# A change to a kernel

A Trainium2 kernel in raw Bass. Each change is traced through the code before it is run; then its result is given, and at the end why.

## The inputs

From the reference program:

~~~python
kernel_name = 'mk_seq_postln_d1_jaxref_r8_39df27'
_drawn_inputs = setup_inputs
def setup_inputs(seed: int=0):
    np.random.seed(seed)
    _w = jnp.asarray
    def _L0_attn_setup():
        import jax, jax.numpy as jnp
        import numpy as np
        D_MODEL = 128
        NUM_HEADS = 16
        D_K = D_MODEL // NUM_HEADS
        ROPE_THETA = 10000.0
        def _apply_rope(t):
            S, dk = (t.shape[-2], t.shape[-1])
            inv_freq = 1.0 / ROPE_THETA ** (jnp.arange(0, dk, 2) / dk)
            angles = jnp.outer(jnp.arange(S), inv_freq)
            cos = jnp.repeat(jnp.cos(angles), 2, axis=-1).astype(t.dtype)
            sin = jnp.repeat(jnp.sin(angles), 2, axis=-1).astype(t.dtype)
            t_even = t[..., 0::2]
            t_odd = t[..., 1::2]
            t_rot = jnp.stack([-t_odd, t_even], axis=-1).reshape(t.shape)
            return t * cos + t_rot * sin
        key = jax.random.key(seed)
        kx, kq, kk, kv, ko = jax.random.split(key, 5)
        B, S = (4, 256)
        std = (2.0 / (D_MODEL + D_MODEL)) ** 0.5
        def w(k):
            return jax.random.truncated_normal(k, -3.0, 3.0, (D_MODEL, D_MODEL), jnp.float32) * std
        return {'x': jax.random.normal(kx, (B, S, D_MODEL), jnp.float32), 'Wq': w(kq), 'Wk': w(kk), 'Wv': w(kv), 'Wo': w(ko)}
    _L0_attn_in = _L0_attn_setup()
    def _L0_ffn_setup():
        import jax, jax.numpy as jnp
        import numpy as np
        B, S, H, E, F = (2, 256, 128, 8, 512)
        key = jax.random.key(seed)
        k1, k2, k3, k4 = jax.random.split(key, 4)
        h = jax.random.normal(k1, (B, S, H), dtype=jnp.float32)
        Wr = jax.random.normal(k2, (H, E), dtype=jnp.float32) / np.sqrt(H)
        W1 = jax.random.normal(k3, (E, H, F), dtype=jnp.float32) / np.sqrt(H)
        W2 = jax.random.normal(k4, (E, F, H), dtype=jnp.float32) / np.sqrt(F)
        return {'h': h, 'Wr': Wr, 'W1': W1, 'W2': W2}
    _L0_ffn_in = _L0_ffn_setup()
    _d = {'L0_attn_x': _L0_attn_in['x'], 'L0_attn_Wq': _L0_attn_in['Wq'], 'L0_attn_Wk': _L0_attn_in['Wk'], 'L0_attn_Wv': _L0_attn_in['Wv'], 'L0_attn_Wo': _L0_attn_in['Wo'], 'L0_ffn_Wr': _L0_ffn_in['Wr'], 'L0_ffn_W1': _L0_ffn_in['W1'], 'L0_ffn_W2': _L0_ffn_in['W2']}
    _x0 = _d['L0_attn_x']
    _d['L0_attn_x'] = jax.random.normal(jax.random.fold_in(jax.random.key(seed), 1), (4, 1024, 128), dtype=_x0.dtype)
    del _x0
    return _d
def setup_inputs(seed=0):
    import zlib
    import numpy as np
    out = dict(_drawn_inputs(seed))
    spreads = {}
    factors = {}
    for name, (base, spread) in spreads.items():
        noise = np.random.default_rng([zlib.crc32(name.encode()), seed]).standard_normal(out[name].shape)
        drawn = base * np.exp(spread * noise) if base else spread * noise
        out[name] = jnp.asarray(drawn.astype(out[name].dtype))
    for name, factor in factors.items():
        out[name] = (out[name] * factor).astype(out[name].dtype)
    return out
~~~

## The kernel

This version passes the check below. Parts that the changes do not touch are left out, as marked.

~~~python
from contextlib import ExitStack
import numpy as np
import concourse.bass as bass
from concourse import mybir
F32 = mybir.dt.float32
BF16 = mybir.dt.bfloat16
U32 = mybir.dt.uint32
ALU = mybir.AluOpType
ACT = mybir.ActivationFunctionType
AX = mybir.AxisListType
P = 128
D = 128
H = 16
DK = D // H
G = 4
NG = H // G
NEG = -3.0e38
EPS = 1e-5
SHIFT_AT = 96
SLOTS = 3
# ... lines 21 to 39 left out
M_ITEMS = max_items()
NE, NM = len(E_ITEMS), len(M_ITEMS)
M_HALF = sum(1 for m in M_ITEMS if m[0] == 0)
# ... lines 43 to 45 left out
PV_LAST = [max(n for n, e in enumerate(E_ITEMS) if e[:2] == g) for g in PV_GROUPS]
# ... lines 47 to 55 stand in the diff
    e_work = [0 if e < start + late else (512 - max(0, P * j - 512 * half)) * len(heads)
              for e, (half, j, heads) in enumerate(E_ITEMS[:stop])]
    m_work = [P * (M_ITEMS[m][1] + 1) * len(M_ITEMS[m][2]) + M_FIXED for _, _, m in maxima]
    steps, n = [], 0
# ... lines 60 to 70 left out
    before = {} if first else {2: [("C", *unit_before(db, g), 1)], 4: [("N", *unit_before(db, g), 1)]}
# ... lines 72 to 77 left out
        for e, steps in plan.items():
# ... lines 79 to 86 left out
def ending(db):
    one = lambda kind, m=0: (kind, db, 0, m)
    ln = [one("L", i) for i in range(LN_STEPS)]
    choice = [one("R", i) for i in range(CHOICE_STEPS)]
    rank = [one("K", i) for i in range(RANK_STEPS)]
# ... lines 92 to 98 stand in the diff
    return [("V", 1, g, 0) for g in units]
def numbered(steps):
    out, n = [], 0
    steps = steps + [("D", 0, 0, i) for i in range(-sum(x[0] in IN_SLOT for x in steps) % SLOTS)]
    for step in steps:
# ... lines 104 to 112 left out
def units_0_1():
    end0, end1 = ending(0)
    own = {6: [("SK", 1, 3, 0)], 8: laid(3)}
    return (frame(1, 0, maxima_of(1, 1), merge(output_steps(1, 0, False), end0, own))
            + frame(1, 1, maxima_of(1, 2), merge(output_steps(1, 1, False), end1)))
# ... lines 118 to 133 stand in the diff
def steps_of_batch(last):
    if not last:
        return numbered([("X", 1, 0, 0)] + units_2_3(False) + units_0_1())
    one = lambda kind, m=0: (kind, 0, 0, m)
# ... lines 138 to 141 left out
def build(nc, x, Wq, Wk, Wv, Wo, Wr, W1, W2, cos, sin, out):
    B, S, _ = x.shape
    E, _, F = W1.shape
    NT = S // P
    FC = F // P
    T = B * NT
# ... lines 148 to 153 stand in the diff
    body, n_body = steps_of_batch(False)
# ... lines 155 to 157 left out
    with ctx:
        def sb(name, shape, dt=F32):
            return ctx.enter_context(nc.sbuf_tensor(name, shape, dt))
        def sem(name):
            return ctx.enter_context(nc.semaphore(name))
        slot = [ctx.enter_context(nc.psum_tensor(f"slot{i}", [P, 2, 512], F32)) for i in range(SLOTS)]
        opsum = [ctx.enter_context(nc.psum_tensor(f"opsum{i}", [P, 512], F32)) for i in range(2)]
        ident = sb("ident", [P, P])
        identb = sb("identb", [P, P], BF16)
        maskb = sb("maskb", [P, P], BF16)
# ... lines 168 to 190 stand in the diff
        wq, wk, wv, wo = (sb(n, [P, D]) for n in ("wq", "wk", "wv", "wo"))
        wqr, wkr = sb("wqr", [P, D]), sb("wkr", [P, D])
# ... lines 193 to 202 stand in the diff
        negm = sb("negm", [P, 2, 2, 16])
# ... lines 204 to 208 left out
        rsum = sb("rsum", [P, 2, 4, G])
# ... lines 210 to 224 stand in the diff
        x_rest_in = sem("x_rest_in")
        ident_done = sem("ident_done")
        keys_zeroed = sem("keys_zeroed")
        zeroed = [sem(f"zeroed{g}") for g in range(NG)]
        w_in = sem("w_in")
        consts = sem("consts")
# ... lines 231 to 233 left out
        vaug_done = sem("vaug_done")
        split_chain = sem("split_chain")
# ... lines 236 to 243 left out
        dve_recip = sem("dve_recip")
# ... lines 245 to 255 stand in the diff
        x1_done = sem("x1_done")
        wr_in = sem("wr_in")
        we_in = sem("we_in")
        spare_in = sem("spare_in")
        rt_chain = sem("rt_chain")
        rt_exp = sem("rt_exp")
        rows_done = sem("rows_done")
# ... lines 263 to 269 stand in the diff
            do(-1, before)
            with eng.Fori(0, B - 1) as b:
# ... lines 272 to 285 left out
        def tokens(b):
            return slice(NT * b, NT * b + NT) if isinstance(b, int) else bass.ds(b * NT, NT)
        def bc(s_):
            return s_.unsqueeze(2).to_broadcast([P, s_.shape[1], D])
        def norm_squares(pool, k, y, sq):
            pool.wait_ge(dve_chain, 4 * k + 3)
            nc.gpsimd.tensor_tensor(sq, y, y, ALU.mult).then_inc(ln_sq, 1)
# ... lines 293 to 295 left out
        def layer_norm(dve, k, y, sq, m):
            v = nc.vector
            if 1 <= m <= 2:
                dve.wait_ge(dve_chain, 4 * k + m)
            if m == 0:
                v.tensor_reduce(stat[:, 0, :], y, AX.X, ALU.add).then_inc(dve_chain, 1)
            elif m == 1:
                v.tensor_scalar(stat[:, 1, :], stat[:, 0, :], 1.0 / D, None, ALU.mult).then_inc(dve_chain, 1)
            elif m == 2:
                v.tensor_tensor(y, y, bc(stat[:, 1, :]), ALU.subtract).then_inc(dve_chain, 1)
            elif m == 3:
                dve.wait_ge(ln_sq, k + 1)
                v.tensor_reduce(stat[:, 2, :], sq, AX.X, ALU.add).then_inc(dve_chain, 1)
            elif m == 4:
                dve.wait_ge(dve_chain, 4 * k + 4)
                v.tensor_scalar(stat[:, 0, :], stat[:, 2, :], 1.0 / D, EPS, ALU.mult, ALU.add).then_inc(ln_var, 1)
            else:
                dve.wait_ge(ln_pow, k + 1)
        def split_step(eng, ops, bb, which, m):
# ... lines 315 to 323 stand in the diff
        @block.sync
        def _(sp):
            xv = x.rearrange("b (t p) d -> p (b t) d", p=P)
            sp.dma_start(xall[:, 0:NT, :], xv[:, 0:NT, :]).then_inc(x_in, 16)
            for dst, src in ((wq, Wq), (wk, Wk), (wv, Wv), (wo, Wo), (cosT, cos), (sinT, sin)):
                sp.dma_start(dst[:, :], src).then_inc(w_in, 16)
# ... lines 330 to 348 left out
            def shift_rows(u, g, half):
                sp.wait_ge(mparts_done, 2 * u + half + 1)
                for part in range(3):
                    sp.dma_start(stq[g][SHIFT_AT + part:SHIFT_AT + part + 1, half, :, :],
                                 mparts[:, half, part, :]).then_inc(mrow_in[half], 16)
# ... lines 354 to 360 stand in the diff
                        store_parts(b + db, m)
                    if kind == "SK":
                        if steps is before:
                            sp.wait_ge(zeroed[g], 2)
                        else:
                            sp.wait_ge(pv_done, 1 + NPV * (NG * b + g + 1))
# ... lines 367 to 371 left out
        def _(pe):
# ... lines 373 to 393 left out
            def fill(b, steps, kind, db, g, m, n):
# ... lines 395 to 454 left out
                elif kind == "AT":
                    taken(pe, b, steps, "N", 0, NG - 1, 1)
                    for t in range(NT):
                        mm = nc.tensor.transpose(at(t), attn[:, t, :], ident[:, :])
# ... lines 459 to 465 stand in the diff
                    for t in range(NT):
                        mm = nc.tensor.matmul(ps[:, 0, E * t:E * t + E], attnT[:, P * t:P * t + P], wr[:, :],
# ... lines 468 to 506 left out
        def _(act):
            act.sem_inc(osb_done, 2)
            def section(b, steps):
                for kind, db, g, m, n in steps:
# ... lines 511 to 530 left out
                    if kind == "C":
                        act.wait_ge(pv_done, 1 + NPV * (NG * (b + db) + g) + (NPV if m else 4))
# ... lines 533 to 543 stand in the diff
            sections(act, section)
        @block.vector
        def _(dve):
# ... lines 547 to 559 left out
            def section(b, steps):
                for kind, db, g, m, n in steps:
# ... lines 562 to 612 left out
                    if kind == "O":
                        dve.wait_ge(filled[s], used + 1)
                        nc.vector.tensor_tensor(res, ps[:, :, :].rearrange("p a (c d) -> p (a c) d", d=D),
                                                xall[:, tokens(b), :], ALU.add).then_inc(left[s], 1)
                    if kind == "L":
                        if m == 0:
                            taken(dve, b, steps, "O", 0, 0, 0)
# ... lines 620 to 626 stand in the diff
                                              ).then_inc(left[s], 1)
                    if kind == "R":
# ... lines 629 to 631 left out
# ... lines 632 to 638 stand in the diff
                                              ps[:, 0, 0:2 * NT * E]).then_inc(left[s], 1)
                    if kind == "K":
                        if m == 0:
                            taken(dve, b, steps, "CT", 0, 0, 0)
# ... lines 643 to 648 stand in the diff
                        dve.sem_inc(left[s], 1)
            def settled():
                dve.sem_inc(dve_settled, 1)
# ... lines 652 to 655 left out
# ... lines 656 to 662 stand in the diff
                    ins = v.tensor_reduce(rs[:, 0, :], cut, AX.X, ALU.max)
                elif m == 1:
                    ins = v.tensor_tensor(cut, cut, over_experts(rs[:, 0, :]), ALU.subtract)
# ... lines 666 to 680 left out
                elif m in (9, 15):
                    ins = v.tensor_tensor(cut if m == 9 else tmp, over_tiles(rev[:, :]), over_experts(rs[:, 3, :]),
                                          ALU.is_equal)
                elif m == 10:
                    ins = v.scalar_tensor_tensor(g, cut, -2.0, g, ALU.mult, ALU.add)
# ... lines 686 to 699 stand in the diff
                cut, ex, g, cand, tmp = (x[:, :, :] for x in rt)
                dve.wait_ge(rt_chain, RT * b + CHOICE_STEPS + m)
                if m < NT:
                    ins = v.tensor_tensor(run[:, m + 1, :], run[:, m, :], before_it[:, 1, m, :], ALU.add)
# ... lines 704 to 707 left out
                elif m == 10:
                    ins = v.tensor_tensor(cand, g, over_tiles(first_rows[:, :]), ALU.add)
                elif m == 11:
                    ins = v.tensor_tensor(ex, cand, cut, ALU.mult)
# ... lines 712 to 721 stand in the diff
                done = [0]
                def step(ins):
                    done[0] += 1
                    ins.then_inc(table_done, 1)
                    dve.wait_ge(table_done, done[0])
# ... lines 727 to 729 left out
                end = tbl[:, 2, 0:E + 1]
                shift = tbl[:, 3, 0:E]
# ... lines 732 to 738 stand in the diff
                step(v.tensor_tensor(begun, deep(share, T), wide(tile_no[:, 0:T], E), ALU.is_gt))
                step(v.tensor_reduce(n_tiles, begun, AX.X, ALU.add))
                step(v.memset(end[:, 0:1], 0.0))
# ... lines 742 to 752 stand in the diff
                step(v.tensor_tensor(over_tiles_of, is_over, wide(n_tiles, NTILES), ALU.mult))
                step(v.tensor_reduce(tiles_over, over_tiles_of, AX.X, ALU.add))
# ... lines 755 to 769 left out
        def _(pool):
# ... lines 771 to 778 left out
            nc.gpsimd.memset(maskb[:, :], 0.0).then_inc(consts, 1)
            pool.wait_ge(consts, 1)
            nc.gpsimd.affine_select(out=maskb[:, :], in_=maskb[:, :], compare_op=ALU.is_ge, fill=NEG, base=0,
                                    pattern=[[-1, P]], channel_multiplier=1).then_inc(consts, 1)
# ... lines 783 to 797 stand in the diff
                                    ).then_inc(consts, 1)
# ... lines 799 to 805 stand in the diff
            def settled():
                pool.sem_inc(pool_settled, 1)
# ... lines 808 to 824 left out
            def section(b, steps):
                for kind, db, g, m, n in steps:
# ... lines 827 to 840 left out
                    if kind == "E" and DIAGONAL[m]:
# ... lines 842 to 851 left out
                        nc.gpsimd.affine_select(out=v, in_=v, compare_op=ALU.is_ge, fill=0.0, base=0,
                                                pattern=pattern, channel_multiplier=-1).then_inc(masked, 1)
# ... lines 854 to 857 left out
                    if kind == "S":
# ... lines 859 to 867 stand in the diff
                        pool.sem_inc(x1_free, 1)
# ... lines 869 to 872 left out
# ... lines 873 to 1039 stand in the diff
    inv = (1.0 / 10000.0 ** (np.arange(0, DK, 2, dtype=np.float32) / np.float32(DK))).astype(np.float32)
    angles = np.outer(np.arange(S, dtype=np.float32), inv).astype(np.float32)
# ... lines 1042 to 1044 left out
def kernel(**inputs):
# ... lines 1046 to 1048 left out
    B, S, _ = inputs["L0_attn_x"].shape
# ... lines 1050 to 1059 left out
~~~

## The check

Each version is built for the chip and then run in the instruction-level simulator with its race detector on. The run must end, and the outputs must be finite and agree with the reference within bounds. A version can fail by a data race, a semaphore race, a deadlock, NaN or inf, wrong values, a read of memory that it has not written, or a refusal by the build. The simulator fills memory that was never written with NaN and refuses most reads of bytes that still belong to an earlier tile.

## Change 1, to the kernel above

~~~diff
--- before.py
+++ after.py
@@ -47,9 +47,9 @@
 GROUP_OF = [PV_GROUPS.index(e[:2]) for e in E_ITEMS]
 NPV = len(PV_GROUPS)
 IN_SLOT = ("E", "M", "MT", "N", "P", "AT", "O", "XT", "LG", "CT", "D")
-LEAD = 4
+LEAD = 7
 M_FIXED = 120
-LN_STEPS, CHOICE_STEPS, RANK_STEPS = 6, 23, 16
+LN_STEPS, CHOICE_STEPS, RANK_STEPS = 6, 24, 16
 def maxima_of(db, g):
     return [(db, g, m) for m in range(NM)]
 def frame(db, g, maxima, extra, start=0, stop=NE, late=0):
@@ -92,7 +92,7 @@
     scatter = [one("S", t) for t in range(8)]
     frame0 = {5: [one("AT")], 7: [one("O")], 8: ln[0:3], 11: ln[3:5], 13: ln[5:6], 14: [one("XT")], 15: [one("LG")]}
     frame0 = merge(frame0, {16 + i: choice[4 * i:4 * i + 4] for i in range(4)})
-    frame1 = {0: choice[16:20], 1: choice[20:23], 2: [one("CT")], 18: [one("F")]}
+    frame1 = {0: choice[16:20], 1: choice[20:24], 2: [one("CT")], 18: [one("F")]}
     frame1 = merge(frame1, {3 + i: rank[3 * i:3 * i + 3] for i in range(6)}, {9 + t: [scatter[t]] for t in range(8)})
     return frame0, frame1
 def laid(*units):
@@ -118,16 +118,13 @@
 def steps_before():
     steps = [("P", 1, 0, m) for m in range(3)] + [("G", 1, 0, i) for i in range(5)] + [("SQ", 1, 0, 0)]
     steps += [("P", 1, 0, 3), ("P", 1, 0, 4)] + [("G", 1, 1, i) for i in range(5)] + [("SQ", 1, 0, 1)]
-    steps += [("SK", 1, 0, 0), ("P", 1, 0, 5)] + laid(*range(NG))
+    steps += [("SK", 1, g, 0) for g in range(NG)] + [("P", 1, 0, 5)] + laid(*range(NG))
     for n, item in enumerate(maxima_of(1, 0)[:M_HALF + LEAD]):
         steps += maximum(*item)
-        if n == M_HALF:
-            steps += [("SK", 1, 1, 0)]
     extra = output_steps(1, 0, True)
     steps += frame(1, 0, maxima_of(1, 0)[M_HALF + LEAD:], extra, stop=E_HALF)
     for item in maxima_of(1, 1)[:LEAD]:
         steps += maximum(*item)
-    steps += [("SK", 1, 2, 0), ("SK", 1, 3, 0)]
     steps += frame(1, 0, maxima_of(1, 1)[LEAD:], extra, start=E_HALF)
     steps += frame(1, 1, maxima_of(1, 2), output_steps(1, 1, False))
     return numbered(steps)
@@ -148,6 +145,7 @@
     NTILES = 2 * T + E
     REGION = (T + 1) * P
     RT, RT_CNT = CHOICE_STEPS + RANK_STEPS, 17
+    DW = D + 2
     SCALE = float(DK) ** -0.5
     assert S == 1024 and D == P and F == 512 and E == 8
     before, n_before = steps_before()
@@ -168,23 +166,20 @@
         before_b = sb("before_b", [P, P], BF16)
         onesb = sb("onesb", [P, P], BF16)
         neg_half = sb("neg_half", [P, NT])
-        zeros = sb("zeros", [P, D])
+        blank = sb("blank", [P, NTILES - 2 * T + E, DW])
         counts = sb("counts", [P, NTILES], mybir.dt.int32)
         first_rows = sb("first_rows", [P, E])
         rev = sb("rev", [P, E])
+        y_row = sb("y_row", [P, 2, NT], mybir.dt.int32)
         tile_no = sb("tile_no", [P, NTILES])
         xall = sb("xall", [P, T, D])
         w1s = sb("w1s", [P, E, F])
         wr = sb("wr", [P, E])
-        chosen = sb("chosen", [P, 2, T, E])
-        gates = sb("gates", [P, 2, T])
-        row_f = sb("row_f", [P, 2, T])
-        y_row = sb("y_row", [P, 2, T], U32)
         run = sb("run", [P, NT + 1, E])
         stat = sb("stat", [P, 4, NT])
         tinfo = sb("tinfo", [P, 3, NTILES], mybir.dt.int32)
-        x_rows = nc.dram_tensor("x_rows", ((E + 1) * REGION, D), F32).ap()
-        y_rows = nc.dram_tensor("y_rows", (NTILES * P, D), F32).ap()
+        x_rows = nc.dram_tensor("x_rows", ((E + 1) * REGION, DW), F32).ap()
+        y_rows = nc.dram_tensor("y_rows", ((NTILES + E) * P, D), F32).ap()
         attention = ctx.enter_context(ExitStack())
         def sb(name, shape, dt=F32):
             return attention.enter_context(nc.sbuf_tensor(name, shape, dt))
@@ -193,10 +188,12 @@
         cosT, sinT = sb("cosT", [P, S]), sb("sinT", [P, S])
         xT = sb("xT", [P, S])
         tcos, tsin = sb("tcos", [P, S]), sb("tsin", [P, S])
-        rope = sb("rope", [P, S])
+        wide_rope = sb("wide_rope", [P, NT * DW])
+        rope = wide_rope[:, 0:S]
         rest = sb("rest", [P, S])
         parts = sb("parts", [P, 2, 3, S], BF16)
         vraw = sb("vraw", [P, NT, D])
+        xnext = vraw
         vaug = [sb(f"vaug{g}", [P, NT, G, 32]) for g in range(NG)]
         stq = [sb(f"stq{g}", [P, 2, G, 512], BF16) for g in range(NG)]
         stk = [sb(f"stk{g}", [P, G, S], BF16) for g in range(NG)]
@@ -210,15 +207,16 @@
         attn = sb("attn", [P, NT, D])
         attnT = tcos
         res = rest[:, :].rearrange("p (t d) -> p t d", t=NT)
-        sq = rope[:, :].rearrange("p (t d) -> p t d", t=NT)
+        sq = rope.rearrange("p (t d) -> p t d", t=NT)
         rt = [sb(f"rt{i}", [P, NT, E]) for i in range(5)]
         cntb = sb("cntb", [P, NT, E], BF16)
         before_it = sb("before_it", [P, 2, NT, E])
         rs = sb("rs", [P, 4, NT])
+        row_f = sb("row_f", [P, 2, NT])
         tbl = sb("tbl", [P, 8, NTILES])
-        x1 = sb("x1", [P, NT, D])
+        x1 = (sb("x1", [P, NT, DW]), wide_rope[:, :].rearrange("p (t d) -> p t d", t=NT))
+        y_of = sb("y_of", [P, 2, NT])
         xr = sb("xr", [P, 2, NT], U32)
-        xnext = sb("xnext", [P, NT, D])
         q_dram = nc.dram_tensor("q_dram", (B, H, 3, DK, S), BF16).ap()
         k_dram = nc.dram_tensor("k_dram", (B, H, 5, DK, S), BF16).ap()
         x_in = sem("x_in")
@@ -245,11 +243,13 @@
         max_chain = sem("max_chain")
         pool_settled = sem("pool_settled")
         dve_settled = sem("dve_settled")
+        act_settled = sem("act_settled")
         xnow_done = sem("xnow_done")
         xnext_done = sem("xnext_done")
         ln_sq = sem("ln_sq")
         ln_var = sem("ln_var")
         ln_pow = sem("ln_pow")
+        x1_twin = sem("x1_twin")
         x1_kept = sem("x1_kept")
         x1_free = sem("x1_free")
         run_zero = sem("run_zero")
@@ -263,7 +263,7 @@
         scattered = sem("scattered")
         table_done = sem("table_done")
         out_done = sem("out_done")
-        N_CONSTS = 13 + 2 * NG
+        N_CONSTS = 16 + 2 * NG
         phase = ctx.enter_context(ExitStack())
         block = phase.enter_context(nc.Block())
         def sections(eng, do):
@@ -315,9 +315,9 @@
             if m:
                 eng.wait_ge(split_chain, 5 * (2 * bb + which) + m)
             if m == 0:
-                ops.tensor_tensor(rope[:, :], tcos[:, :], tsin[:, :], ALU.add).then_inc(split_chain, 1)
+                ops.tensor_tensor(rope, tcos[:, :], tsin[:, :], ALU.add).then_inc(split_chain, 1)
             elif m == 2:
-                ops.tensor_tensor(rest[:, :], rope[:, :], parts[:, which, 0, :], ALU.subtract).then_inc(split_chain, 1)
+                ops.tensor_tensor(rest[:, :], rope, parts[:, which, 0, :], ALU.subtract).then_inc(split_chain, 1)
             else:
                 ops.tensor_tensor(parts[:, which, 2, :], rest[:, :], parts[:, which, 1, :], ALU.subtract
                                   ).then_inc(split_chain, 1)
@@ -354,7 +354,7 @@
             for t in range(NTILES - 2 * T):
                 if t == 0:
                     sp.wait_ge(consts, N_CONSTS)
-                sp.dma_start(x_rows[E * REGION + P * t:E * REGION + P * (t + 1), :], zeros[:, :]).then_inc(spare_in, 16)
+                sp.dma_start(x_rows[E * REGION + P * t:E * REGION + P * (t + 1), :], blank[:, E + t, :]).then_inc(spare_in, 16)
             def section(b, steps):
                 for kind, db, g, m, n in steps:
                     if kind == "SQ":
@@ -459,7 +459,7 @@
                 elif kind == "XT":
                     pe.wait_ge(x1_done, b + 1)
                     for t in range(NT):
-                        mm = nc.tensor.transpose(at(t), x1[:, t, :], ident[:, :])
+                        mm = nc.tensor.transpose(at(t), x1[0][:, t, 0:D], ident[:, :])
                 elif kind == "LG":
                     taken(pe, b, steps, "XT", 0, 0, 0)
                     pe.wait_ge(wr_in, 16)
@@ -533,11 +533,14 @@
                         nc.scalar.activation(osb[:, m, :], opsum[m][:, :], ACT.Copy).then_inc(osb_done, 1)
                     if kind == "G" and m in (1, 3):
                         act.wait_ge(split_chain, 5 * (2 * (b + db) + g) + m)
-                        nc.scalar.activation(parts[:, g, m // 2, :], rope[:, :] if m == 1 else rest[:, :],
+                        nc.scalar.activation(parts[:, g, m // 2, :], rope if m == 1 else rest[:, :],
                                              ACT.Copy).then_inc(split_chain, 1)
                     if kind == "R" and m == 2:
                         act.wait_ge(rt_chain, RT * b + 2)
                         nc.scalar.activation(rt[1][:, :, :], rt[0][:, :, :], ACT.Exp).then_inc(rt_exp, 1)
+                    if kind == "XT":
+                        act.wait_ge(x1_done, b + 1)
+                        nc.scalar.activation(x1[1][:, :, 0:D], x1[0][:, :, 0:D], ACT.Copy).then_inc(x1_twin, 1)
                     if kind in ("AT", "XT"):
                         act.wait_ge(filled[s], used + 1)
                         nc.scalar.activation(attnT[:, :], flat, ACT.Copy).then_inc(left[s], 1)
@@ -620,7 +623,7 @@
                         layer_norm(dve, b, res, sq, m)
                         if m == LN_STEPS - 1:
                             dve.wait_ge(x1_free, b + 1)
-                            nc.vector.tensor_tensor(x1[:, :, :], res, bc(stat[:, 3, :]), ALU.mult).then_inc(x1_done, 1)
+                            nc.vector.tensor_tensor(x1[0][:, :, 0:D], res, bc(stat[:, 3, :]), ALU.mult).then_inc(x1_done, 1)
                     if kind == "LG":
                         dve.wait_ge(filled[s], used + 1)
                         nc.vector.tensor_copy(rt[0][:, :, :].rearrange("p t e -> p (t e)"), ps[:, 0, 0:NT * E]
@@ -632,7 +635,7 @@
                         if m == 0:
                             dve.wait_ge(x1_done, b + 1)
                             settled()
-                            nc.vector.tensor_copy(xall[:, tokens(b), :], x1[:, :, :]).then_inc(x1_kept, 1)
+                            nc.vector.tensor_copy(xall[:, tokens(b), :], x1[0][:, :, 0:D]).then_inc(x1_kept, 1)
                     if kind == "CT":
                         dve.wait_ge(filled[s], used + 1)
                         nc.vector.tensor_copy(before_it[:, :, :, :].rearrange("p w t e -> p (w t e)"),
@@ -643,6 +646,8 @@
                         rank(b, m)
                     if kind == "X":
                         dve.wait_ge(x_rest_in, 16)
+                        dve.wait_ge(vaug_done, NG * (b + 1))
+                        settled()
                         nc.vector.tensor_copy(xnext[:, :, :], xall[:, tokens(b + 1), :]).then_inc(xnext_done, 1)
                     if kind == "D":
                         dve.wait_ge(filled[s], used + 1)
@@ -656,7 +661,6 @@
             def choose(b, m):
                 v = nc.vector
                 cut, ex, g, cand, tmp = (x[:, :, :] for x in rt)
-                one, two = (chosen[:, k, tokens(b), :] for k in range(2))
                 if m:
                     dve.wait_ge(rt_chain, RT * b + m)
                 if m == 0:
@@ -686,14 +690,15 @@
                 elif m == 16:
                     ins = v.tensor_tensor(cntb[:, :, :], cut, tmp, ALU.add)
                 elif m in (17, 18):
-                    settled()
-                    ins = v.tensor_copy(*((one, cut) if m == 17 else (two, tmp)))
+                    ins = v.tensor_copy(x1[m - 17][:, :, D].bitcast(U32), y_of[:, m - 17, :])
                 elif m == 19:
+                    ins = v.tensor_scalar(y_of[:, :, :], y_of[:, :, :], float(NT * P), None, ALU.add)
+                elif m == 20:
                     ins = v.tensor_tensor(rs[:, 2, :], rs[:, 0, :], rs[:, 1, :], ALU.add)
-                elif m == 20:
+                elif m == 21:
                     ins = v.reciprocal(rs[:, 3, :], rs[:, 2, :])
                 else:
-                    ins = v.tensor_tensor(gates[:, m - 21, tokens(b)], rs[:, m - 21, :], rs[:, 3, :], ALU.mult)
+                    ins = v.tensor_tensor(x1[m - 22][:, :, D + 1], rs[:, m - 22, :], rs[:, 3, :], ALU.mult)
                 ins.then_inc(rt_chain, 1)
             def rank(b, m):
                 v = nc.vector
@@ -712,10 +717,9 @@
                 elif m == 12:
                     ins = v.tensor_tensor(g, cand, tmp, ALU.mult)
                 elif m in (13, 14):
-                    ins = v.tensor_reduce(row_f[:, m - 13, tokens(b)], ex if m == 13 else g, AX.X, ALU.add)
+                    ins = v.tensor_reduce(row_f[:, m - 13, :], ex if m == 13 else g, AX.X, ALU.add)
                 else:
-                    settled()
-                    ins = v.tensor_copy(xr[:, :, :], row_f[:, :, tokens(b)])
+                    ins = v.tensor_copy(xr[:, :, :], row_f[:, :, :])
                 ins.then_inc(rt_chain, 1)
             def tables(dve):
                 v = nc.vector
@@ -732,7 +736,6 @@
                 is_over = tsin[:, 0:NTILES * E].rearrange("p (t e) -> p t e", e=E)
                 over_tiles_of = sinT[:, 0:NTILES * E].rearrange("p (t e) -> p t e", e=E)
                 begun = tsin[:, 0:E * T].rearrange("p (e t) -> p e t", e=E)
-                mine = sinT[:, 0:T * E].rearrange("p (t e) -> p t e", e=E)
                 wide = lambda s_, n: s_.unsqueeze(1).to_broadcast([P, n, s_.shape[1]])
                 deep = lambda s_, n: s_.unsqueeze(2).to_broadcast([P, s_.shape[1], n])
                 step(v.tensor_scalar(share, n_e, 1.0 / P, None, ALU.mult))
@@ -742,11 +745,6 @@
                 for e in range(E):
                     step(v.tensor_tensor(end[:, e + 1:e + 2], end[:, e:e + 1], n_tiles[:, e:e + 1], ALU.add))
                 step(v.scalar_tensor_tensor(shift, end[:, 0:E], float(P), first_rows[:, :], ALU.mult, ALU.subtract))
-                for k in range(2):
-                    step(v.tensor_tensor(mine, chosen[:, k], wide(shift, T), ALU.mult))
-                    step(v.tensor_reduce(tbl[:, 4, 0:T], mine, AX.X, ALU.add))
-                    step(v.tensor_tensor(tbl[:, 5, 0:T], tbl[:, 4, 0:T], row_f[:, k, :], ALU.add))
-                    step(v.tensor_copy(y_row[:, k, :], tbl[:, 5, 0:T]))
                 step(v.tensor_tensor(is_over, deep(tile_no[:, :], E), wide(end[:, 1:E + 1], NTILES), ALU.is_ge))
                 expert, tiles_over, row = (tbl[:, i, 0:NTILES] for i in (6, 7, 4))
                 step(v.tensor_reduce(expert, is_over, AX.X, ALU.add))
@@ -783,15 +781,19 @@
             pool.wait_ge(ident_done, 2)
             nc.gpsimd.tensor_copy(identb[:, :], ident[:, :]).then_inc(consts, 1)
             nc.gpsimd.memset(neg_half[:, :], -0.5).then_inc(consts, 1)
-            nc.gpsimd.memset(zeros[:, :], 0.0).then_inc(consts, 1)
+            nc.gpsimd.memset(blank[:, :, :], 0.0).then_inc(consts, 1)
             nc.gpsimd.memset(onesb[:, :], 1.0).then_inc(consts, 1)
             nc.gpsimd.memset(before_b[:, :], 1.0).then_inc(consts, 1)
             nc.gpsimd.iota(counts[:, :], [[1, NTILES]], base=0, channel_multiplier=0).then_inc(consts, 1)
-            pool.wait_ge(consts, 8)
+            nc.gpsimd.iota(y_row[:, :, :], [[T * P, 2], [P, NT]], base=0, channel_multiplier=1).then_inc(consts, 1)
+            pool.wait_ge(consts, 9)
+            nc.gpsimd.iota(blank[:, :, D].bitcast(U32), [[P, NTILES - 2 * T + E]], base=2 * T * P,
+                           channel_multiplier=1).then_inc(consts, 1)
             nc.gpsimd.affine_select(out=before_b[:, :], in_=before_b[:, :], compare_op=ALU.is_gt, fill=0.0, base=0,
                                     pattern=[[1, P]], channel_multiplier=-1).then_inc(consts, 1)
             nc.gpsimd.tensor_copy(tile_no[:, :], counts[:, :]).then_inc(consts, 1)
-            pool.wait_ge(consts, 10)
+            nc.gpsimd.tensor_copy(y_of[:, :, :], y_row[:, :, :]).then_inc(consts, 1)
+            pool.wait_ge(consts, 13)
             nc.gpsimd.tensor_scalar(first_rows[:, :], tile_no[:, 0:E], float(REGION), 0.0, ALU.mult, ALU.add
                                     ).then_inc(consts, 1)
             nc.gpsimd.tensor_scalar(rev[:, :], tile_no[:, 0:E], -1.0, float(E), ALU.mult, ALU.add
@@ -799,7 +801,7 @@
             nc.gpsimd.memset(tinfo[:, :, :], 0).then_inc(consts, 1)
             for g in range(NG):
                 nc.gpsimd.memset(vaug[g][:, :, :, :], 0.0).then_inc(consts, 1)
-            pool.wait_ge(consts, 13 + NG)
+            pool.wait_ge(consts, 16 + NG)
             for g in range(NG):
                 nc.gpsimd.memset(vaug[g][:, :, :, DK:DK + 1], 1.0).then_inc(consts, 1)
             pool.wait_ge(consts, N_CONSTS)
@@ -859,9 +861,11 @@
                         if m == 0:
                             pool.wait_ge(rt_chain, RT * b + RT)
                             settled()
+                            pool.wait_ge(x1_twin, b + 1)
+                            settled()
                         for k in range(2):
                             nc.gpsimd.indirect_dma_start(
-                                x_rows, bass.IndirectOffsetOnAxis(ap=xr[:, k, m:m + 1], axis=0), x1[:, m, :], None
+                                x_rows, bass.IndirectOffsetOnAxis(ap=xr[:, k, m:m + 1], axis=0), x1[k][:, m, :], None
                             ).then_inc(scattered, 16)
                     if kind == "F":
                         pool.wait_ge(scattered, 16 * 2 * NT * (b + 1))
@@ -873,167 +877,165 @@
         def sb(name, shape, dt=F32):
             return experts.enter_context(nc.sbuf_tensor(name, shape, dt))
         w2s = sb("w2s", [P, E, FC, D])
-        LAG = 6
-        xin = [sb(f"xin{i}", [P, D]) for i in range(3)]
-        xinT = [sb(f"xinT{i}", [P, P]) for i in range(3)]
-        hid = [sb(f"hid{i}", [P, F]) for i in range(3)]
-        hidT = [sb(f"hidT{i}", [P, FC, P]) for i in range(3)]
-        y = [sb(f"y{i}", [P, D]) for i in range(3)]
-        yk = [sb(f"yk{i}", [P, 2, NT, D]) for i in range(2)]
-        acc = [sb(f"acc{i}", [P, NT, D]) for i in range(2)]
-        prod = sb("prod", [P, NT, D])
-        sq = sb("sq2", [P, NT, D])
-        x_ps, y_ps = opsum
-        hid_ps = [slot[i][:, 0, :] for i in range(3)]
-        hidT_ps = [slot[i][:, 1, :] for i in range(3)]
+        XB, SB = 8, 4
+        xin = [sb(f"xin{i}", [P, DW]) for i in range(XB)]
+        xinT = [sb(f"xinT{i}", [P, P]) for i in range(SB)]
+        hid = [sb(f"hid{i}", [P, F]) for i in range(SB)]
+        w1e = [sb(f"w1e{i}", [P, F]) for i in range(SB)]
+        y = [sb(f"y{i}", [P, D]) for i in range(SB)]
+        yk = [sb(f"yk{b}", [P, 2, NT, D]) for b in range(B)]
+        sq = [sb(f"sq{i}", [P, NT, D]) for i in range(2)]
+        x_ps = [opsum[i][:, 0:P] for i in range(2)]
+        hid_ps = [slot[i // 2][:, i % 2, :] for i in range(SB)]
+        y_ps = [slot[2][:, i, 0:D] for i in range(2)]
         tails_in = sem("tails_in")
-        tile_in = [sem(f"tile_in{i}") for i in range(3)]
+        tile_in = [sem(f"tile_in{i}") for i in range(XB)]
         x_turned = sem("x_turned")
         xT_out = sem("xT_out")
+        w1_there = sem("w1_there")
         hid_made = sem("hid_made")
         hid_out = sem("hid_out")
-        hid_turned = sem("hid_turned")
-        hidT_out = sem("hidT_out")
         y_made = sem("y_made")
         y_out = sem("y_out")
-        y_stored = [sem(f"y_stored{i}") for i in range(3)]
-        gathered = [sem(f"gathered{i}") for i in range(2)]
+        y_stored = [sem(f"y_stored{i}") for i in range(SB)]
+        yk_in = [sem(f"yk_in{b}") for b in range(B)]
+        summed = sem("summed")
         mixed = sem("mixed")
         out_ready = sem("out_ready")
-        out_stored = [sem(f"out_stored{i}") for i in range(2)]
+        out_stored = sem("out_stored")
         phase = ctx.enter_context(ExitStack())
         block = phase.enter_context(nc.Block())
-        def tile_loop(eng, step, first, last):
-            assert first % 3 == 0 and (NTILES - first) % 3 == 0
-            for k in range(first):
-                step(k, k % 3, k // 3)
-            with eng.Fori(0, (NTILES - first) // 3) as i:
-                for u in range(3):
-                    step(3 * i + (first + u), u, i + first // 3)
+        def tile_loop(eng, step, last):
+            assert NTILES % XB == 0 and XB % SB == 0
+            for k in range(XB):
+                step(k, k % XB, k // XB)
+            with eng.Fori(1, NTILES // XB) as i:
+                for u in range(XB):
+                    step(XB * i + u, u, i)
             for k in range(NTILES, NTILES + last):
-                step(k, k % 3, k // 3)
+                step(k, k % XB, k // XB)
         def there(k):
             return not isinstance(k, int) or 0 <= k < NTILES
+        def after_first(k, n):
+            return not isinstance(k, int) or k >= n
         @block.sync
         def _(sp):
             sp.dma_start(w2s[:, :, :, :], W2.rearrange("e (c p) h -> p e c h", p=P)).then_inc(we_in, 16)
             sp.wait_ge(scattered, 16 * 2 * T)
             for e in range(E):
                 row = sp.value_load(tinfo[0:1, 2, e:e + 1], min_val=REGION * e, max_val=REGION * e + T * P)
-                sp.dma_start(x_rows[bass.ds(row, P), :], zeros[:, :]).then_inc(tails_in, 16)
+                sp.dma_start(x_rows[bass.ds(row, P), :], blank[:, e, :]).then_inc(tails_in, 16)
             sp.wait_ge(tails_in, 16 * E)
             sp.wait_ge(spare_in, 16 * (NTILES - 2 * T))
             def step(k, u, r):
-                if there(k):
-                    row = sp.value_load(tinfo[0:1, 1, bass.ds(k, 1)], min_val=0, max_val=(E + 1) * REGION - P)
-                    if not (isinstance(k, int) and k < 3):
-                        sp.wait_ge(x_turned, k - 2)
-                    sp.dma_start(xin[u][:, :], x_rows[bass.ds(row, P), :]).then_inc(tile_in[u], 16)
-                if there(k - LAG):
-                    sp.wait_ge(y_out, k - LAG + 1)
-                    sp.dma_start(y_rows[bass.ds((k - LAG) * P, P), :], y[u][:, :]).then_inc(y_stored[u], 16)
-            tile_loop(sp, step, LAG, LAG)
+                row = sp.value_load(tinfo[0:1, 1, bass.ds(k, 1)], min_val=0, max_val=(E + 1) * REGION - P)
+                if after_first(k, XB):
+                    sp.wait_ge(y_stored[u % SB], 16 * (XB // SB * (r - 1) + u // SB + 1))
+                sp.dma_start(xin[u][:, :], x_rows[bass.ds(row, P), :]).then_inc(tile_in[u], 16)
+            tile_loop(sp, step, 0)
+            for i in range(SB):
+                sp.wait_ge(y_stored[i], 16 * NTILES // SB)
+            for b in range(B):
+                for k in range(2):
+                    at = (k * T + b * NT) * P
+                    sp.dma_start(yk[b][:, k], y_rows[at:at + NT * P].rearrange("(t p) d -> p t d", p=P)
+                                 ).then_inc(yk_in[b], 16)
             for b in range(B):
                 sp.wait_ge(out_ready, b + 1)
-                sp.dma_start(out[b].rearrange("(t p) d -> p t d", p=P), acc[b % 2][:, :, :]).then_inc(out_stored[b % 2], 16)
-            for i in range(2):
-                sp.wait_ge(out_stored[i], 16 * B // 2)
+                sp.dma_start(out[b].rearrange("(t p) d -> p t d", p=P), yk[b][:, 1]).then_inc(out_stored, 16)
+            sp.wait_ge(out_stored, 16 * B)
         @block.tensor
         def _(pe):
             pe.wait_ge(we_in, 32)
             def expert(k):
                 return pe.value_load(tinfo[0:1, 0, bass.ds(k, 1)], min_val=0, max_val=E - 1)
+            def turn_x(k, u, r):
+                pe.wait_ge(tile_in[u], 16 * (r + 1))
+                if after_first(k, 2):
+                    pe.wait_ge(xT_out, k - 1)
+                nc.tensor.transpose(x_ps[u % 2], xin[u][:, 0:D], ident[:, :]).then_inc(x_turned, 1)
+            def first(k, u):
+                pe.wait_ge(xT_out, k + 1)
+                pe.wait_ge(w1_there, k + 1)
+                if after_first(k, SB):
+                    pe.wait_ge(hid_out, k - SB + 1)
+                for c in range(FC):
+                    mm = nc.tensor.matmul(hid_ps[u % SB][:, P * c:P * c + P], w1e[u % SB][:, P * c:P * c + P],
+                                          xinT[u % SB][:, :], start=True, stop=True, skip_group_check=True)
+                mm.then_inc(hid_made, 1)
             def second(k, u):
                 e = expert(k)
-                pe.wait_ge(hidT_out, k + 1)
-                if not (isinstance(k, int) and k == 0):
-                    pe.wait_ge(y_out, k)
+                pe.wait_ge(hid_out, k + 1)
+                if after_first(k, 2):
+                    pe.wait_ge(y_out, k - 1)
                 for c in range(FC):
-                    mm = nc.tensor.matmul(y_ps[:, 0:D], hidT[u][:, c, :], w2s[:, bass.ds(e, 1), c, :],
+                    mm = nc.tensor.matmul(y_ps[u % 2], hid[u % SB][:, P * c:P * c + P], w2s[:, bass.ds(e, 1), c, :],
                                           start=(c == 0), stop=(c == FC - 1))
                 mm.then_inc(y_made, 1)
-            def turn_hidden(k, u):
-                pe.wait_ge(hid_out, k + 1)
-                for c in range(FC):
-                    mm = nc.tensor.transpose(hidT_ps[u][:, P * c:P * c + P], hid[u][:, P * c:P * c + P], ident[:, :])
-                mm.then_inc(hid_turned, 1)
-            def first(k, u):
-                e = expert(k)
-                pe.wait_ge(xT_out, k + 1)
-                nc.tensor.matmul(hid_ps[u], xinT[u][:, :], w1s[:, bass.ds(e, 1), :], start=True, stop=True
-                                 ).then_inc(hid_made, 1)
-            def turn_x(k, u, r):
-                pe.wait_ge(tile_in[u], 16 * (r + 1))
-                if not (isinstance(k, int) and k == 0):
-                    pe.wait_ge(xT_out, k)
-                nc.tensor.transpose(x_ps[:, 0:P], xin[u][:, :], ident[:, :]).then_inc(x_turned, 1)
             def step(k, u, r):
                 if there(k):
                     turn_x(k, u, r)
                 if there(k - 1):
-                    first(k - 1, (u - 1) % 3)
+                    first(k - 1, (u - 1) % XB)
                 if there(k - 2):
-                    turn_hidden(k - 2, (u - 2) % 3)
-                if there(k - 3):
-                    second(k - 3, u)
-            tile_loop(pe, step, 3, 3)
+                    second(k - 2, (u - 2) % XB)
+            tile_loop(pe, step, 2)
         @block.scalar
         def _(act):
+            act.wait_ge(we_in, 32)
             def step(k, u, r):
                 if there(k):
-                    act.wait_ge(x_turned, k + 1)
-                    nc.scalar.activation(xinT[u][:, :], x_ps[:, 0:P], ACT.Copy).then_inc(xT_out, 1)
-                if there(k - 1):
-                    act.wait_ge(hid_made, k)
-                    nc.scalar.activation(hid[(u - 1) % 3][:, :], hid_ps[(u - 1) % 3], ACT.Relu).then_inc(hid_out, 1)
-            tile_loop(act, step, 3, 1)
+                    e = act.value_load(tinfo[0:1, 0, bass.ds(k, 1)], min_val=0, max_val=E - 1)
+                    if after_first(k, SB):
+                        act.wait_ge(hid_made, k - SB + 1)
+                        act.sem_inc(act_settled, 1)
+                    nc.scalar.activation(w1e[u % SB][:, :], w1s[:, bass.ds(e, 1), :].rearrange("p e f -> p (e f)"),
+                                         ACT.Copy).then_inc(w1_there, 1)
+                if there(k - 2):
+                    act.wait_ge(hid_made, k - 1)
+                    nc.scalar.activation(hid[(u - 2) % SB][:, :], hid_ps[(u - 2) % SB], ACT.Relu).then_inc(hid_out, 1)
+            tile_loop(act, step, 2)
         @block.vector
         def _(dve):
             def step(k, u, r):
+                if there(k):
+                    dve.wait_ge(x_turned, k + 1)
+                    nc.vector.tensor_copy(xinT[u % SB][:, :], x_ps[u % 2]).then_inc(xT_out, 1)
                 if there(k - 2):
-                    dve.wait_ge(hid_turned, k - 1)
-                    nc.vector.tensor_copy(hidT[(u - 2) % 3][:, :, :].rearrange("p c t -> p (c t)"),
-                                          hidT_ps[(u - 2) % 3]).then_inc(hidT_out, 1)
-                if there(k - 3):
-                    dve.wait_ge(y_made, k - 2)
-                    if not (isinstance(k, int) and k < LAG):
-                        dve.wait_ge(y_stored[u], 16 * (r - 1))
-                    nc.vector.tensor_copy(y[u][:, :], y_ps[:, 0:D]).then_inc(y_out, 1)
-            tile_loop(dve, step, LAG, 3)
+                    v = (u - 2) % XB
+                    dve.wait_ge(y_made, k - 1)
+                    if after_first(k - 2, SB):
+                        stored = XB // SB * (r - (u < 2)) + v // SB
+                        dve.wait_ge(y_stored[v % SB], 16 * stored)
+                    nc.vector.tensor_scalar(y[v % SB][:, :], y_ps[v % 2], xin[v][:, D + 1:D + 2], None, ALU.mult
+                                            ).then_inc(y_out, 1)
+            tile_loop(dve, step, 2)
             v = nc.vector
             for b in range(B):
-                def link(i, ins):
-                    ins.then_inc(mixed, 1)
-                    dve.wait_ge(mixed, 4 * b + i)
-                yy, total = yk[b % 2], acc[b % 2]
-                dve.wait_ge(gathered[b % 2], 16 * 2 * NT * (b // 2 + 1))
-                if b >= 2:
-                    dve.wait_ge(out_stored[b % 2], 16 * (b // 2))
-                link(1, v.tensor_tensor(prod[:, :, :], yy[:, 0], bc(gates[:, 0, tokens(b)]), ALU.mult))
-                link(2, v.tensor_tensor(total[:, :, :], prod[:, :, :], xall[:, tokens(b), :], ALU.add))
-                link(3, v.tensor_tensor(prod[:, :, :], yy[:, 1], bc(gates[:, 1, tokens(b)]), ALU.mult))
-                link(4, v.tensor_tensor(total[:, :, :], total[:, :, :], prod[:, :, :], ALU.add))
+                total = yk[b][:, 1]
+                dve.wait_ge(summed, b + 1)
+                v.tensor_tensor(total, total, yk[b][:, 0], ALU.add).then_inc(mixed, 1)
+                dve.wait_ge(mixed, b + 1)
                 for m in range(LN_STEPS):
-                    layer_norm(dve, B + b, total[:, :, :], sq[:, :, :], m)
-                v.tensor_tensor(total[:, :, :], total[:, :, :], bc(stat[:, 3, :]), ALU.mult).then_inc(out_ready, 1)
+                    layer_norm(dve, B + b, total, sq[b % 2][:, :, :], m)
+                v.tensor_tensor(total, total, bc(stat[:, 3, :]), ALU.mult).then_inc(out_ready, 1)
         @block.gpsimd
         def _(pool):
-            for u in range(3):
-                pool.wait_ge(y_stored[u], 16 * NTILES // 3)
-            def gather(b):
-                if b >= 2:
-                    pool.wait_ge(mixed, 4 * (b - 1))
-                for t in range(NT):
-                    for k in range(2):
-                        nc.gpsimd.indirect_dma_start(
-                            yk[b % 2][:, k, t, :], None, y_rows,
-                            bass.IndirectOffsetOnAxis(ap=y_row[:, k, NT * b + t:NT * b + t + 1], axis=0)
-                        ).then_inc(gathered[b % 2], 16)
-            gather(0)
+            def step(k, u, r):
+                pool.wait_ge(y_out, k + 1)
+                pool.sem_inc(pool_settled, 1)
+                nc.gpsimd.indirect_dma_start(
+                    y_rows, bass.IndirectOffsetOnAxis(ap=xin[u][:, D:D + 1].bitcast(U32), axis=0), y[u % SB][:, :], None
+                ).then_inc(y_stored[u % SB], 16)
+            tile_loop(pool, step, 0)
+            def add(b):
+                pool.wait_ge(yk_in[b], 32)
+                nc.gpsimd.tensor_tensor(yk[b][:, 0], yk[b][:, 0], xall[:, tokens(b), :], ALU.add).then_inc(summed, 1)
+            add(0)
             for b in range(B):
                 if b + 1 < B:
-                    gather(b + 1)
-                norm_squares(pool, B + b, acc[b % 2][:, :, :], sq[:, :, :])
+                    add(b + 1)
+                norm_squares(pool, B + b, yk[b][:, 1], sq[b % 2][:, :, :])
                 norm_power(pool, B + b)
         phase.close()
 def rope_tables(S):
~~~

### Trace

1. The hunks in order.
 - `LEAD` 4→7, `CHOICE_STEPS` 23→24, and `choice[20:24]`.
 - `steps_before`: all four `SK` steps move ahead of `("P", 1, 0, 5)`.
 - `DW = 130`. `zeros` becomes `blank [P,16,130]`; `y_row` is now an int32 iota; `chosen` and `gates` go. `x_rows` gets 130 columns and `y_rows` gets (72+8)*128 rows.
 - `rope` becomes a view of `wide_rope`, `xnext = vraw`, and `x1` a pair whose second half is `wide_rope`. `y_of` is new.
 - New semaphores `act_settled` and `x1_twin`; `N_CONSTS` 13→16 (+2*NG).
 - An ACT twin copy at `XT`, DVE writes of columns D and D+1, and a wait on `vaug_done` at `X`.
 - `tables` loses the `y_row` steps; Pool constants are renumbered; the scatter reads `x1[k]`.
 - The expert phase is rewritten: rings of 8 and 4, weights copied to `w1e`, hidden made transposed, output scattered by the row number carried in `xin`.

2. Constants. In order on Pool: maskb 1, select 2, identb 3, neg_half 4, blank 5, onesb 6, before_b 7, counts 8, y_row 9. `pool.wait_ge(consts, 9)` covers the blank memset before the iota into its column D, and before_b. Then blank iota 10, select 11, tile_no 12, y_of 13. `wait 13` covers tile_no for first_rows (14) and rev (15); tinfo is 16. The vaug memsets reach 16+4, then 4 more make 24 = `N_CONSTS`. The count agrees.

3. Choice steps. m=16 makes `cntb`, so `RT_CNT = 17` still holds. m=17 and 18 copy `y_of` into column D, 19 adds 1024, 20 adds, 21 takes the reciprocal, 22 and 23 write gates with `rs[:, m - 22]`. The schedule issues 0–15, 16–19 and 20–23, which is all 24. `rank` waits on `CHOICE_STEPS + m`, Pool on RT = 40 per batch. Each step waits for its predecessor, so the +1024 cannot overtake the copies.

4. Row numbers. `y_of` is k*4096 + 128t + p, plus 1024 per batch, at most 8191: exact in fp32, converted to U32 by the copy. The later load takes `at = (k * T + b * NT) * P`, which is the same layout. Blank rows number from 64*128 to 80*128−1, inside `y_rows`. Tails use blank 0–7 and spare tiles 8–15, so destinations are unique within and across scatters.

5. Does `x1[1]` collide with `sq` or `rope`? Pool writes `sq`, DVE reduces it at m=3, and m=4 waits `dve_chain, 4 * k + 4`. `x1_done` follows, and the ACT twin copy waits `x1_done, b + 1`. DVE's columns D and D+1 come later on DVE itself and share no byte with ACT's `0:D`. Pool's scatter waits both rt_chain and `x1_twin`. The next `sq` write is on Pool after `F`, which waits for every scatter. Closed for `sq`.

6. Is the next `split_step` m=0, which writes `rope`, ordered after the scatters that read `wide_rope`? On Pool, `F` precedes it by program order with the completion wait. On DVE it would need a wait on `x1_free` or its like. The G lines of DVE and Pool are left out, so the issuing engine is not shown; no failure follows from printed lines. A residual risk remains.

7. `xnext = vraw`. X waits `vaug_done, NG * (b + 1)`: before body 0 the four `laid` steps give 4, and each body lays four more by `own`'s `laid(3)` and the hidden steps. The readers of vraw are therefore done. P step 5's product follows the transposes in PE order, and matmuls complete in program order, so vraw is not overwritten early. X leads the body, so it waits only on earlier steps.

8. `x1[0]` reuse: L5 waits `x1_free, b + 1`, which Pool raises after scatters that followed `x1_twin`; this covers ACT's read too. PE's `XT` read was drained before DVE took `LG`.

9. Early `SK`: in `before` SP waits `zeroed[g] >= 2`. Both `SQ` steps precede it. `LEAD = 7` moves maxima earlier; the item list and the buffers behind it are partly left out. Unit 1's maxima use `stk[1]`, now loaded sooner.

10. Expert ring, SP. T=32, NTILES=72, XB=8, and Fori runs 1..8. At k=8, u=0, r=1 the wait is `y_stored[0] >= 16`, tile 0's store. At k=13 (u=5) it is `y_stored[1] >= 32`, tile 5. At k=71 (r=8, u=7) it is `y_stored[3] >= 16*16`, tile 63. Every reader of that `xin` (PE, DVE's gate, Pool's offsets) precedes the store.

11. DVE's `stored`. At k=6, tile 4: 2*0+1 = 1, which is tile 0's store. At k=8, u=0: r−1=0, v=6, so 1, tile 2's store. At k=73: r=9, u=1, v=7 give 2*8+1 = 17, tile 67's store. Thus each residue has one DMA in flight, which answers the warning about two transfers sharing one semaphore.

12. PE, ACT and DVE cycles. PE step k: turn k (xT_out ≥ k−1), first k−1 (xT_out, w1_there ≥ k, hid_out ≥ k−4), second k−2 (hid_out ≥ k−1, y_out ≥ k−3). ACT step k needs hid_made ≥ k−3, then ≥ k−1, which PE step k−1 gives. DVE step k needs the turn of k, then y_made ≥ k−1 from PE step k. Every wait is met by an earlier or same step that does not wait back. The last two trips, 72 and 73, run second(70) and second(71).

13. Buffers. `w1e` is refilled after hid_made k−3, tile k−4's read. `hid` for tile k−2 replaces tile k−6, whose `second` precedes first(k−2) on PE. `xinT` for tile k replaces k−4, read before turn k. The PSUM page says banks must not be shared at once: hidden uses four banks, y two, x two, eight in all, each guarded by its drain.

14. Mathematics and operands. `w1e` as stationary and `xinT` as moving give [f, token]; each 128-column chunk uses `start=True` but none accumulates, so clearing the bank's bits harms nothing. `second` contracts f = 128c + p against `w2s`, laid out the same way. DVE multiplies one PSUM input by an SBUF [P,1] fp32 scalar, which is legal. ACT waits for 32 on `we_in` before reading `w1s`.

15. Ending. SP waits 288 per `y_stored` (18 tiles each), loads `yk`, 32 per batch. Pool adds xall, `summed` lets DVE add, `mixed` orders the norm. Pool's add(b+1) needs only its loads, so no cycle forms. `sq[b % 2]` is rewritten only after `dve_chain` has passed its old read.

16. Space: attention growth is about 1.2 KiB (blank up 7.6 KiB; xnext, chosen and gates down); the total cannot be formed from printed lines. The expert phase gives up the attention buffers.

17. Nothing printed fails. The riskiest new access is the scatter from `wide_rope`; `pool.wait_ge(x1_twin, b + 1)` closes its start and `F`'s wait on `scattered` its end on Pool. The unseen G lines and `LEAD` keep some doubt, with a race the likeliest alternative. The forecast is a pass.

Verdict before the run: it passes the check (chance of passing: 73 in 100).

### Result

The version passed the check.

## Why change 1 passed

A near version failed with a data race:

~~~text
RaceCondition: Single-core race (core 0)
WRITE(y_rows) without proper synchronization with prior op WRITE(y_rows) that updates y_stored0 to 288, but this WRITE only waited on y_stored0 >= 272. Both are SDMA packets (numbered per (queue, engine) ring, over the whole run, in the order their producers registered them): prior is packets on SWDGE queue 0 (qPoolDynamic) engines 8,9,10,11,12,13,14,15 (#132 on engine 0); current is packets on SWDGE queue 0 (qPoolDynamic) engines 0,1,2,3,4,5,6,7,8,9,10,11,12,13,14,15 (#133 on engine 0): the two DMAs spray these bytes over their engines differently (or the simulator does not know which engine  [cut]
[cut]
~~~

From that version to this one (the hunks that bear on the fault; 16 others are left out):

~~~diff
--- before.py
+++ after.py
@@ -167,5 +167,5 @@
         onesb = sb("onesb", [P, P], BF16)
         neg_half = sb("neg_half", [P, NT])
-        zeros = sb("zeros", [P, DW])
+        blank = sb("blank", [P, NTILES - 2 * T + E, DW])
         counts = sb("counts", [P, NTILES], mybir.dt.int32)
         first_rows = sb("first_rows", [P, E])
@@ -180,5 +180,5 @@
         tinfo = sb("tinfo", [P, 3, NTILES], mybir.dt.int32)
         x_rows = nc.dram_tensor("x_rows", ((E + 1) * REGION, DW), F32).ap()
-        y_rows = nc.dram_tensor("y_rows", (1 + 2 * T * P, D), F32).ap()
+        y_rows = nc.dram_tensor("y_rows", ((NTILES + E) * P, D), F32).ap()
         attention = ctx.enter_context(ExitStack())
         def sb(name, shape, dt=F32):
@@ -354,5 +355,5 @@
                 if t == 0:
                     sp.wait_ge(consts, N_CONSTS)
-                sp.dma_start(x_rows[E * REGION + P * t:E * REGION + P * (t + 1), :], zeros[:, :]).then_inc(spare_in, 16)
+                sp.dma_start(x_rows[E * REGION + P * t:E * REGION + P * (t + 1), :], blank[:, E + t, :]).then_inc(spare_in, 16)
             def section(b, steps):
                 for kind, db, g, m, n in steps:
@@ -779,15 +782,17 @@
             nc.gpsimd.tensor_copy(identb[:, :], ident[:, :]).then_inc(consts, 1)
             nc.gpsimd.memset(neg_half[:, :], -0.5).then_inc(consts, 1)
-            nc.gpsimd.memset(zeros[:, :], 0.0).then_inc(consts, 1)
+            nc.gpsimd.memset(blank[:, :, :], 0.0).then_inc(consts, 1)
             nc.gpsimd.memset(onesb[:, :], 1.0).then_inc(consts, 1)
             nc.gpsimd.memset(before_b[:, :], 1.0).then_inc(consts, 1)
             nc.gpsimd.iota(counts[:, :], [[1, NTILES]], base=0, channel_multiplier=0).then_inc(consts, 1)
-            nc.gpsimd.iota(y_row[:, :, :], [[T * P, 2], [P, NT]], base=1, channel_multiplier=1).then_inc(consts, 1)
+            nc.gpsimd.iota(y_row[:, :, :], [[T * P, 2], [P, NT]], base=0, channel_multiplier=1).then_inc(consts, 1)
             pool.wait_ge(consts, 9)
+            nc.gpsimd.iota(blank[:, :, D].bitcast(U32), [[P, NTILES - 2 * T + E]], base=2 * T * P,
+                           channel_multiplier=1).then_inc(consts, 1)
             nc.gpsimd.affine_select(out=before_b[:, :], in_=before_b[:, :], compare_op=ALU.is_gt, fill=0.0, base=0,
                                     pattern=[[1, P]], channel_multiplier=-1).then_inc(consts, 1)
             nc.gpsimd.tensor_copy(tile_no[:, :], counts[:, :]).then_inc(consts, 1)
             nc.gpsimd.tensor_copy(y_of[:, :, :], y_row[:, :, :]).then_inc(consts, 1)
-            pool.wait_ge(consts, 12)
+            pool.wait_ge(consts, 13)
             nc.gpsimd.tensor_scalar(first_rows[:, :], tile_no[:, 0:E], float(REGION), 0.0, ALU.mult, ALU.add
                                     ).then_inc(consts, 1)
@@ -920,5 +925,5 @@
             for e in range(E):
                 row = sp.value_load(tinfo[0:1, 2, e:e + 1], min_val=REGION * e, max_val=REGION * e + T * P)
-                sp.dma_start(x_rows[bass.ds(row, P), :], zeros[:, :]).then_inc(tails_in, 16)
+                sp.dma_start(x_rows[bass.ds(row, P), :], blank[:, e, :]).then_inc(tails_in, 16)
             sp.wait_ge(tails_in, 16 * E)
             sp.wait_ge(spare_in, 16 * (NTILES - 2 * T))
@@ -933,5 +938,5 @@
             for b in range(B):
                 for k in range(2):
-                    at = 1 + (k * T + b * NT) * P
+                    at = (k * T + b * NT) * P
                     sp.dma_start(yk[b][:, k], y_rows[at:at + NT * P].rearrange("(t p) d -> p t d", p=P)
                                  ).then_inc(yk_in[b], 16)
~~~

The easiest place to break is the new per-tile scatter into `y_rows`. Up to four are in flight, one per `y_stored` semaphore, and nothing orders one against another, so their destination rows must differ. The DMA page says likewise that one DMA's scatter indices must be unique and that nothing orders DMAs across engines.

Padding rows carry a destination too. The line that keeps them apart is the iota on `blank[:, :, D].bitcast(U32)` with `[[P, NTILES - 2 * T + E]]` and `base=2 * T * P`: rows 8192 to 10239. Tails take `blank[:, e, :]`, spare tiles `blank[:, E + t, :]`, and `y_rows` holds `(NTILES + E) * P` = 10240 rows. Token rows stay in 0 to 8191.

The near version padded from one `zeros` tile, so every padding row named row 0, the spare row of its `1 + 2 * T * P` rows (tokens began at 1, loads at `1 + (k * T + b * NT) * P`). Its message names two Pool-queue writes to `y_rows`: the prior raises y_stored0 to 288 (18th store, tile 68); the current had waited only for 272, tile 64's count, and is likely tile 69's scatter. The shared row is likely row 0; the message prints no rows.

The trace in hindsight. Step 1 says that all four `SK` steps move: the first already stood ahead of `("P", 1, 0, 5)`, and only three moved. Step 4 decided it: blank rows run from 8192 to 10239, tails use blank 0–7 and spare tiles 8–15, hence "unique within and across scatters", the property the near version lacked. Step 11 adds that only one store per residue is in flight, which leaves other residues unordered. Step 17 still ranked the `wide_rope` scatter as riskiest.

Steps 6, 7 and 9 rested partly on left-out lines: who issues the G steps, how `vraw` is filled and transposed, the item lists behind `LEAD`. The race-checked pass settles those in the simulator for the schedule run; a chip run is not run.

To carry over. When a gather is replaced by scatters that overlap in flight, list the destination of every row, padding included, and check that no two rows share one unless a completion wait stands between their writes.
